# A change to a kernel

A Trainium2 kernel in raw Bass. Each change is traced through the code before it is run; then its result is given, and at the end why.

## The inputs

From the reference program:

~~~python
kernel_name = 'mk_cond_resid_d4_seqx_r2_c711b4'
~~~

The reference program's inputs, by name, type and shape:

~~~text
x: float32 [2, 2048, 512]
itok_B_0_63: int32 [2]
itok_B_0_7: int32 [2]
itok_B_0_8: int32 [2]
itok_B_0_3: int32 [2]
L0_cond_W: float32 [64, 512, 512]
L0_cond_b: float32 [64, 512]
L1_cond_wi: float32 [2048, 512]
L1_cond_wo: float32 [512, 2048]
L1_cond_common_wi_a: float32 [16, 512]
L1_cond_common_wi_b: float32 [2048, 16]
L1_cond_common_wo_a: float32 [16, 2048]
L1_cond_common_wo_b: float32 [512, 16]
L1_cond_experts_wi_a: float32 [8, 16, 512]
L1_cond_experts_wi_b: float32 [8, 2048, 16]
L1_cond_experts_wo_a: float32 [8, 16, 2048]
L1_cond_experts_wo_b: float32 [8, 512, 16]
L2_cond_W1: float32 [10, 512, 128]
L2_cond_b1: float32 [10, 128]
L2_cond_W2: float32 [10, 128, 512]
L2_cond_b2: float32 [10, 512]
L2_cond_gamma: float32 [10, 512]
L2_cond_beta: float32 [10, 512]
L3_cond_lora_A: float32 [4, 16, 512]
L3_cond_lora_B: float32 [4, 512, 16]
L3_cond_lang_embed: float32 [4, 512]
~~~

## The kernel

This version passes the check below. Parts that the changes do not touch are left out, as marked.

~~~python
from contextlib import ExitStack
import concourse.bass as bass
from concourse import mybir
F32 = mybir.dt.float32
F16 = mybir.dt.float16
I32 = mybir.dt.int32
ALU = mybir.AluOpType
ACT = mybir.ActivationFunctionType
P = 128
D = 512
F = 2048
NB = 2
T = 512
GROUPS = 8
PASSES = GROUPS + 1
HALF = T // 2
QUARTER = T // 4
PER_SEQ = GROUPS // NB
DC = D // P
FC = F // P
RANK = 16
R2 = 2 * RANK
R6 = 3 * R2
W0_SCALE = 64.0
HIDDEN_SCALE = 16.0
WO_SCALE = 64.0
LORA_ALPHA = 2.0
WI_B_SCALE = 4.0
WI_A_SCALE = LORA_ALPHA * HIDDEN_SCALE / WI_B_SCALE
WO_B_SCALE = 4.0
WO_A_SCALE = LORA_ALPHA * WO_SCALE / WO_B_SCALE
W1_SCALE = 32.0
W2_SCALE = 16.0
A3_SCALE = 64.0
B3_SCALE = 64.0
LN_EPS = 1e-5
STAGE_SLOTS = 6
HIDDEN_SLOTS = 3
SUM_SLOTS = 2
WARM_UPS = 20
SMALL_LOADS = 16 * (4 * NB - 1)
B2_AT, GAMMA_AT, BETA_AT, B1_AT, VEC2 = 0, DC, 2 * DC, 3 * DC, 3 * DC + 1
# ... lines 43 to 61 left out
def build(nc, x, ids, w0, b0, wi, wo, wi_a, wi_b, wo_a, wo_b, w1, w2, vec2, a3, b3, emb, out):
# ... lines 63 to 68 left out
    with ctx:
        def sb(name, shape, dt=F32):
            return ctx.enter_context(nc.sbuf_tensor(name, shape, dt))
        def sem(name):
            return ctx.enter_context(nc.semaphore(name))
# ... lines 74 to 91 left out
        x2 = sb("x2", [P, DC, T])
        x23_h, x23_l = (sb(f"x23_{p}", [P, DC, T], F16) for p in "hl")
# ... lines 94 to 99 left out
        rstd = sb("rstd", [P, T])
        low_s = sb("low_s", [R6, T], F16)
        b0_s = sb("b0_s", [P, NB, DC])
        vec2_s = sb("vec2_s", [P, NB, VEC2])
        emb_s = sb("emb_s", [P, NB, DC])
# ... lines 105 to 109 left out
        acc = [ctx.enter_context(nc.psum_tensor(f"acc{m}", [P, T], F32)) for m in range(DC)]
        hid = [ctx.enter_context(nc.psum_tensor(f"hid{m}", [P, T], F32)) for m in range(2)]
        side = ctx.enter_context(nc.psum_tensor("side", [P, T], F32))
        merge = ctx.enter_context(nc.psum_tensor("merge", [P, T], F32))
        l0_bank = [hid[0], hid[1], hid[0], hid[1]]
        whole = (slice(0, T), side, [side])
        half = (slice(0, HALF), side, [side])
        parts = [(slice(0, QUARTER), hid[0], [acc[0], acc[1], side]),
                 (slice(QUARTER, HALF), hid[1], [acc[2], acc[3], merge])]
        def merge_bank(b, u):
            return side if b == 0 and u % 2 else merge
        b0_in = sem("b0_in")
        small_in = sem("small_in")
# ... lines 123 to 131 left out
        down_done = sem("down_done")
        stat_done = [sem(f"stat_done{n}") for n in range(2)]
        low_done = sem("low_done")
        lora_done = sem("lora_done")
# ... lines 136 to 138 left out
        hid_high = sem("hid_high")
        x2_high = sem("x2_high")
        up_full = sem("up_full")
        adapted = sem("adapted")
        total_high = [sem(f"total_high{n}") for n in range(2)]
        squared = sem("squared")
        std_done = sem("std_done")
        scaled = sem("scaled")
        x3_high = sem("x3_high")
        low_high = sem("low_high")
        out_biased = sem("out_biased")
        plain_high = sem("plain_high")
        a3_high = sem("a3_high")
        merged_high = sem("merged_high")
# ... lines 153 to 159 left out
        x2_full = sem("x2_full")
        x2_low = sem("x2_low")
        up_low = sem("up_low")
        y_full = sem("y_full")
        summed = [sem(f"summed{n}") for n in range(2)]
        total_low = [sem(f"total_low{n}") for n in range(2)]
        centred = sem("centred")
        rstd_done = sem("rstd_done")
        normed = sem("normed")
        x3_full = sem("x3_full")
        x3_low = sem("x3_low")
        low_low = sem("low_low")
        out_ready = sem("out_ready")
# ... lines 173 to 198 left out
            def chosen(n, rows):
                return [sp.value_load(ids_s[0:1, NB * n + b:NB * n + b + 1], min_val=0, max_val=rows - 1)
                        for b in range(NB)]
# ... lines 202 to 224 left out
            def load_x(s):
                sp.wait_ge(x_low, DC * s)
                sp.dma_start(x_in[:, :, :], x[s]).then_inc(x_loaded, 16)
            def store(t, group, first, where):
                cols = where[0]
                for m in range(DC):
                    sp.wait_ge(out_ready, DC * t + m + 1)
                    sp.dma_start(out[group, :, m, first:first + cols.stop - cols.start], o[:, m, cols])\
                        .then_inc(stored, 16)
# ... lines 234 to 271 left out
        def _(pool):
            pool.memset(ident[:, :], 0.0).then_inc(const_set, 1)
            pool.memset(ones[:, :], 1.0 / D).then_inc(const_set, 1)
            pool.memset(eps[:, :], LN_EPS).then_inc(const_set, 1)
            pool.wait_ge(const_set, 1)
            pool.affine_select(out=ident[:, :], in_=ident[:, :], compare_op=ALU.not_equal, fill=1.0,
                               base=0, pattern=[[-1, P]], channel_multiplier=1).then_inc(const_set, 1)
            for item in order:
                if item[0] == "w":
                    _, b, u = item
                    n = 2 * FC * b + u
                    pool.wait_ge(merged_high, n + 1)
                    src = wsum[:, n % SUM_SLOTS, :]
                    high, low = ((w[:, u // 2].rearrange("p c f -> p (c f)") if u % 2 == 0 else v[:, u // 2, :])
                                 for w, v in ((wi_h, wo_h), (wi_l, wo_l)))
                    pool.tensor_tensor(low, src, high, ALU.subtract).then_inc(merged_low, 1)
        @block.tensor
        def _(pe):
            def three(dst, weights, data, first=True, last=True):
                (wh, wl), (xh, xl) = weights, data
                pe.matmul(dst, wh, xh, start=first, stop=False)
                pe.matmul(dst, wh, xl, start=False, stop=False)
                return pe.matmul(dst, wl, xh, start=False, stop=last)
# ... lines 295 to 348 left out
            def adapter_down(t, b, m, where):
                if m == 0:
                    pe.wait_ge(up_full, 2 * t + 2)
                    pe.wait_ge(up_low, t + 1)
                    pe.wait_ge(tile_done, at["W2", b, 0] + 1)
                if m >= len(where[2]):
                    pe.wait_ge(adapted, DC * t + m - len(where[2]) + 1)
                d = slice(m * P, (m + 1) * P)
                cols, bank = where[0], where[2][m % len(where[2])]
                three(bank[:, cols], (w2_h[:, b, d], w2_l[:, b, d]), (up_h[:, cols], up_l[:, cols]))\
                    .then_inc(down_done, 1)
            def statistic(t, n, where):
                pe.wait_ge(total_low[n], t + 1)
                cols, bank = where[:2]
                pe.matmul(bank[:, cols], ones[:, :], total_h[:, cols], start=True, stop=False)
                pe.matmul(bank[:, cols], ones[:, :], total_l[:, cols], start=False, stop=True).then_inc(stat_done[n], 1)
            def lora_low(t, b, where):
                pe.wait_ge(x3_high, DC * t + DC)
                pe.wait_ge(x3_low, DC * t + DC)
                pe.wait_ge(a3_low, b + 1)
                cols, bank = where[:2]
                for c in range(DC):
                    pe.matmul(bank[0:R2, cols], a3_s[:, b, c, :], x23_h[:, c, cols], start=c == 0, stop=False)
                    last = pe.matmul(bank[0:R2, cols], a3_s[:, b, c, :], x23_l[:, c, cols], start=False,
                                     stop=c == DC - 1)
                last.then_inc(low_done, 1)
            def lora_up(t, b, m, where):
                if m == 0:
                    pe.wait_ge(low_high, 2 * t + 2)
                    pe.wait_ge(low_low, t + 1)
                    pe.wait_ge(tile_done, at["B3", b, 0] + 1)
                if m >= len(where[2]):
                    pe.wait_ge(out_biased, DC * t + m - len(where[2]) + 1)
                d = slice(m * P, (m + 1) * P)
                cols, bank = where[0], where[2][m % len(where[2])]
                pe.matmul(bank[:, cols], b3_s[:, b, d], low_s[:, cols], start=True, stop=True)\
                    .then_inc(lora_done, 1)
            def first_product(s, b, k, cols, prep):
                if k == 0:
                    pe.wait_ge(x1_low, DC * s + DC)
# ... lines 389 to 411 left out
            def step(s, b, prep, tail=None, tail_b=None, cols=whole[0], x_pass=None, x_cols=whole[0]):
                t = s - 1
                if tail:
                    for m in range(DC):
                        layer0(s, b, m, cols, s if x_pass is None else x_pass, x_cols)
                        if prep:
                            merge_lora(b, m)
                    adapter_up(t, tail_b, tail)
                else:
                    first_layer0(b)
                for k in range(FC + 2):
                    if k < FC:
                        first_product(s, b, k, cols, prep)
                    if k == 0 and not tail:
                        merge_lora(b, 3)
                    if prep and k < FC - 2:
                        merge_lora(b, 2 * k + 4)
                    if tail:
                        if k in (1, 2, 3):
                            adapter_down(t, tail_b, (0, 1, 3)[k - 1], tail)
                        if k in (5, 8):
                            statistic(t, (k - 5) // 3, tail)
                        if k == 13:
                            lora_low(t, tail_b, tail)
                        if k in (14, 15):
                            lora_up(t, tail_b, 2 * (k - 14), tail)
                    if k >= 2:
                        second_product(s, b, k - 2, cols, prep, tail)
                    if prep and k < FC - 2:
                        merge_lora(b, 2 * k + 5)
                    if tail:
                        if k == 2:
                            adapter_down(t, tail_b, 2, tail)
                        if k in (14, 15):
                            lora_up(t, tail_b, 2 * (k - 14) + 1, tail)
# ... lines 447 to 465 left out
            for n in range(2):
                for h in range(2):
                    statistic(t + h, n, parts[h])
            for h in range(2):
                lora_low(t + h, b, parts[h])
            for h in range(2):
                for m in range(DC):
                    lora_up(t + h, b, m, parts[h])
        @block.scalar
        def _(act):
            def high_plain(item):
                n = at[item]
                if item[0] == "W0":
                    act.wait_ge(eye_added, DC * item[1] + item[2] + 1)
                else:
                    act.wait_ge(stage_in[n % STAGE_SLOTS], 16 * (n // STAGE_SLOTS + 1))
                scale, src, high, _, _ = plain_tile(item)
                act.activation(high, src, ACT.Copy, scale=scale).then_inc(plain_high, 1)
            def high_a3(b):
                act.wait_ge(small_in, SMALL_LOADS)
                act.activation(a3_s[:, b, :, 0:RANK], a3_in[:, b, :, :], ACT.Copy, scale=A3_SCALE)\
                    .then_inc(a3_high, 1)
            def high_merged(b, u):
                n = 2 * FC * b + u
                act.wait_ge(tile_done, at["w", b, u] + 1)
                high = wi_h[:, u // 2].rearrange("p c f -> p (c f)") if u % 2 == 0 else wo_h[:, u // 2, :]
                act.activation(high, wsum[:, n % SUM_SLOTS, :], ACT.Copy).then_inc(merged_high, 1)
            def split_x(s):
                act.wait_ge(x_loaded, 16 * s)
                for c in range(DC):
                    act.activation(x_h[:, c, :], x_in[:, c, :], ACT.Copy).then_inc(x_high, 1)
            def high_x2(t, where):
                cols = where[0]
                for m in range(DC):
                    act.wait_ge(x2_full, DC * t + m + 1)
                    act.activation(x23_h[:, m, cols], x2[:, m, cols], ACT.Copy).then_inc(x2_high, 1)
            def leave_layer0(s, b, m, banks, cols):
                act.wait_ge(l0_done, DC * s + m + 1)
                act.activation(x1[:, m, cols], banks[m][:, cols], ACT.Identity, bias=b0_s[:, b, m:m + 1],
                               scale=1.0 / W0_SCALE).then_inc(x1_full, 1)
            def adapter_relu(t, b, where):
                act.wait_ge(up_done, t + 1)
                cols, bank = where[:2]
                for dst in (up, up_h):
                    act.activation(dst[:, cols], bank[:, cols], ACT.Relu, bias=vec2_s[:, b, B1_AT:B1_AT + 1],
                                   scale=1.0 / W1_SCALE).then_inc(up_full, 1)
            def high_hidden(s, k, cols):
                act.wait_ge(hid_done, FC * s + k + 1)
                if k >= HIDDEN_SLOTS:
                    act.wait_ge(chunk_done, (FC - 1) * s + k - HIDDEN_SLOTS + 1)
                act.activation(hid_h[:, k % HIDDEN_SLOTS, cols], hid[k % 2][:, cols], ACT.Relu).then_inc(hid_high, 1)
            def leave_adapter(t, b, m, where):
                act.wait_ge(down_done, DC * t + m + 1)
                cols, bank = where[0], where[2][m % len(where[2])]
                act.activation(y[:, m, cols], bank[:, cols], ACT.Identity, bias=vec2_s[:, b, B2_AT + m:B2_AT + m + 1],
                               scale=1.0 / W2_SCALE).then_inc(adapted, 1)
            def high_total(t, n, where):
                cols = where[0]
                act.wait_ge(summed[n], 3 * t + 3)
                act.activation(total_h[:, cols], total[:, cols], ACT.Copy).then_inc(total_high[n], 1)
            def square(t, group, where):
                cols = where[0]
                act.wait_ge(stored, 16 + 16 * DC * group)
                for m in range(DC):
                    act.wait_ge(centred, DC * t + m + 1)
                    act.activation(o[:, m, cols], y[:, m, cols], ACT.Square).then_inc(squared, 1)
            def std(t, where):
                cols, bank = where[:2]
                act.wait_ge(stat_done[1], t + 1)
                act.activation(rstd[:, cols], bank[:, cols], ACT.Sqrt, bias=eps[:, :]).then_inc(std_done, 1)
            def scale_and_shift(t, b, where):
                cols = where[0]
                for m in range(DC):
                    act.wait_ge(normed, DC * t + m + 1)
                    act.activation(y[:, m, cols], y[:, m, cols], ACT.Identity,
                                   bias=vec2_s[:, b, BETA_AT + m:BETA_AT + m + 1],
                                   scale=vec2_s[:, b, GAMMA_AT + m:GAMMA_AT + m + 1]).then_inc(scaled, 1)
            def high_x3(t, where):
                cols = where[0]
                for m in range(DC):
                    act.wait_ge(x3_full, DC * t + m + 1)
                    act.activation(x23_h[:, m, cols], y[:, m, cols], ACT.Copy).then_inc(x3_high, 1)
            def high_low_rank(t, where):
                cols, bank = where[:2]
                act.wait_ge(low_done, t + 1)
                for first in (0, 2 * R2):
                    act.activation(low_s[first:first + R2, cols], bank[0:R2, cols], ACT.Copy).then_inc(low_high, 1)
            def leave_lora(t, b, m, where):
                cols, bank = where[0], where[2][m % len(where[2])]
                act.wait_ge(lora_done, DC * t + m + 1)
                act.activation(o[:, m, cols], bank[:, cols], ACT.Identity, bias=emb_s[:, b, m:m + 1],
                               scale=1.0 / (A3_SCALE * B3_SCALE)).then_inc(out_biased, 1)
            def plain(b, k):
                for item in plan[PER_SEQ * b, k]:
                    if item[0] == "B3":
                        high_a3(item[1])
                    if item[0] != "w":
                        high_plain(item)
            def step(s, b, prep, tail=None, tail_b=None, cols=whole[0], more=True):
                t = s - 1
                if tail:
                    high_x2(t, tail)
                    for m in range(DC):
                        leave_layer0(s, b, m, l0_bank, cols)
                        if prep:
                            high_merged(b, m)
                    adapter_relu(t, tail_b, tail)
                else:
                    high_merged(b, 0)
                    for m in range(DC):
                        leave_layer0(s, b, m, acc, cols)
                    high_merged(b, 1)
                    high_merged(b, 2)
                for k in range(FC):
                    high_hidden(s, k, cols)
                    if k == 0 and not tail:
                        high_merged(b, 3)
                    if prep and k < FC - 2:
                        high_merged(b, 2 * k + 4)
                    if tail:
                        if k in (1, 2, 3):
                            leave_adapter(t, tail_b, (0, 1, 3)[k - 1], tail)
                        if k in (3, 6):
                            high_total(t, (k - 3) // 3, tail)
                        if k == 5:
                            square(t, t, tail)
                        if k == 8:
                            std(t, tail)
                        if k == 9:
                            scale_and_shift(t, tail_b, tail)
                        if k == 10:
                            high_x3(t, tail)
                        if k == 13:
                            high_low_rank(t, tail)
                        if k in (14, 15):
                            leave_lora(t, tail_b, 2 * (k - 14), tail)
                    if prep and k < FC - 2:
                        high_merged(b, 2 * k + 5)
                    if tail:
                        if k == 2:
                            leave_adapter(t, tail_b, 2, tail)
                        if k in (14, 15):
                            leave_lora(t, tail_b, 2 * (k - 14) + 1, tail)
                    if prep and (PER_SEQ * b, k) in plan:
                        plain(b, k)
                    if k == 13 and more:
                        split_x(s + 1)
# ... lines 613 to 631 left out
                high_x2(t + h, parts[h])
            for h in range(2):
                adapter_relu(t + h, b, parts[h])
            for h in range(2):
                for m in range(DC):
                    leave_adapter(t + h, b, m, parts[h])
            for h in range(2):
                high_total(t + h, 0, parts[h])
            for h in range(2):
                square(t + h, t, parts[h])
            for h in range(2):
                high_total(t + h, 1, parts[h])
            for h in range(2):
                std(t + h, parts[h])
            for h in range(2):
                scale_and_shift(t + h, b, parts[h])
            for h in range(2):
                high_x3(t + h, parts[h])
            for h in range(2):
                high_low_rank(t + h, parts[h])
            for h in range(2):
                for m in range(DC):
                    leave_lora(t + h, b, m, parts[h])
        @block.vector
        def _(dve):
            def add_eye(item):
                _, b, c = item
                n = at[item]
                dve.wait_ge(stage_in[n % STAGE_SLOTS], 16 * (n // STAGE_SLOTS + 1))
                part = stage[:, n % STAGE_SLOTS, c * P:(c + 1) * P]
                dve.tensor_tensor(part, part, ident[:, :], ALU.add).then_inc(eye_added, 1)
            def low_plain(item):
                dve.wait_ge(plain_high, plain_at[item] + 1)
                scale, src, high, low, rows = plain_tile(item)
                dve.scalar_tensor_tensor(low[rows], src[rows], scale, high[rows], ALU.mult, ALU.subtract)\
                    .then_inc(tile_done, 1)
            def low_a3(b):
                dve.wait_ge(a3_high, b + 1)
                dve.scalar_tensor_tensor(a3_s[:, b, :, RANK:R2], a3_in[:, b, :, :], A3_SCALE, a3_s[:, b, :, 0:RANK],
                                         ALU.mult, ALU.subtract).then_inc(a3_low, 1)
            def sum_unit(b, u):
                n = 2 * FC * b + u
                slot = at["w", b, u]
                dve.wait_ge(stage_in[slot % STAGE_SLOTS], 16 * (slot // STAGE_SLOTS + 1))
                dve.wait_ge(merge_done, n + 1)
                if n >= SUM_SLOTS:
                    dve.wait_ge(merged_low, n - SUM_SLOTS + 1)
                dve.scalar_tensor_tensor(wsum[:, n % SUM_SLOTS, :], stage[:, slot % STAGE_SLOTS, :],
                                         HIDDEN_SCALE if u % 2 == 0 else WO_SCALE, merge_bank(b, u)[:, :],
                                         ALU.mult, ALU.add).then_inc(tile_done, 1)
            def split_x(s):
                for c in range(DC):
                    dve.wait_ge(x_high, DC * s + c + 1)
                    dve.tensor_tensor(x_l[:, c, :], x_in[:, c, :], x_h[:, c, :], ALU.subtract).then_inc(x_low, 1)
            def leave_layer1(t, m, done, where):
                cols = where[0]
                dve.wait_ge(acc_done, done)
                dve.scalar_tensor_tensor(x2[:, m, cols], acc[m][:, cols], 1.0 / (HIDDEN_SCALE * WO_SCALE),
                                         x1[:, m, cols], ALU.mult, ALU.add).then_inc(x2_full, 1)
            def low_x2(t, m, where):
                cols = where[0]
                dve.wait_ge(x2_high, DC * t + m + 1)
                dve.tensor_tensor(x23_l[:, m, cols], x2[:, m, cols], x23_h[:, m, cols], ALU.subtract)\
                    .then_inc(x2_low, 1)
# ... lines 696 to 701 left out
            def low_hidden(s, k, cols):
                slot = k % HIDDEN_SLOTS
                dve.wait_ge(hid_high, FC * s + k + 1)
                dve.scalar_tensor_tensor(hid_l[:, slot, cols], hid[k % 2][:, cols], 0.0, hid_h[:, slot, cols],
                                         ALU.max, ALU.subtract).then_inc(hid_low, 1)
            def adapter_low(t, where):
                cols = where[0]
                dve.wait_ge(up_full, 2 * t + 2)
                dve.tensor_tensor(up_l[:, cols], up[:, cols], up_h[:, cols], ALU.subtract).then_inc(up_low, 1)
            def add_x2(t, m, where):
                cols = where[0]
                dve.wait_ge(adapted, DC * t + m + 1)
                dve.tensor_tensor(y[:, m, cols], y[:, m, cols], x2[:, m, cols], ALU.add).then_inc(y_full, 1)
            def add_chunk(t, n, m, where):
                cols = where[0]
                src, ready = ((y, y_full), (o, squared))[n]
                dve.wait_ge(ready, DC * t + m + 1)
                if m == 1:
                    so_far = src[:, 0, cols]
                else:
                    so_far = total[:, cols]
                    dve.wait_ge(summed[n], 3 * t + m - 1)
                dve.tensor_tensor(total[:, cols], so_far, src[:, m, cols], ALU.add).then_inc(summed[n], 1)
            def low_total(t, n, where):
                cols = where[0]
                dve.wait_ge(total_high[n], t + 1)
                dve.tensor_tensor(total_l[:, cols], total[:, cols], total_h[:, cols], ALU.subtract)\
                    .then_inc(total_low[n], 1)
            def centre(t, where):
                cols, bank = where[:2]
                dve.wait_ge(stat_done[0], t + 1)
                for m in range(DC):
                    dve.tensor_tensor(y[:, m, cols], y[:, m, cols], bank[:, cols], ALU.subtract).then_inc(centred, 1)
            def invert(t, where):
                cols = where[0]
                dve.wait_ge(std_done, t + 1)
                dve.reciprocal(rstd[:, cols], rstd[:, cols]).then_inc(rstd_done, 1)
            def normalise(t, where):
                cols = where[0]
                dve.wait_ge(rstd_done, t + 1)
                for m in range(DC):
                    dve.tensor_tensor(y[:, m, cols], y[:, m, cols], rstd[:, cols], ALU.mult).then_inc(normed, 1)
            def add_x3(t, where):
                cols = where[0]
                for m in range(DC):
                    dve.wait_ge(scaled, DC * t + m + 1)
                    dve.tensor_tensor(y[:, m, cols], y[:, m, cols], x2[:, m, cols], ALU.add).then_inc(x3_full, 1)
            def low_x3(t, where):
                cols = where[0]
                for m in range(DC):
                    dve.wait_ge(x3_high, DC * t + m + 1)
                    dve.tensor_tensor(x23_l[:, m, cols], y[:, m, cols], x23_h[:, m, cols], ALU.subtract)\
                        .then_inc(x3_low, 1)
            def low_low_rank(t, where):
                cols, bank = where[:2]
                dve.wait_ge(low_high, 2 * t + 2)
                dve.tensor_tensor(low_s[R2:2 * R2, cols], bank[0:R2, cols], low_s[0:R2, cols], ALU.subtract)\
                    .then_inc(low_low, 1)
            def add_out(t, m, where):
                cols = where[0]
                dve.wait_ge(out_biased, DC * t + m + 1)
                dve.tensor_tensor(o[:, m, cols], o[:, m, cols], y[:, m, cols], ALU.add).then_inc(out_ready, 1)
            def plain(b, k):
                for item in plan[PER_SEQ * b, k]:
                    if item[0] == "W0":
                        add_eye(item)
                    if item[0] == "B3":
                        low_a3(item[1])
                    if item[0] != "w":
                        low_plain(item)
            def step(s, b, prep, tail=None, cols=whole[0], more=True):
                t = s - 1
                if tail:
                    for m in range(DC):
                        leave_layer1(t, m, DC * t + m + 1, tail)
                    for m in range(DC):
                        low_x2(t, m, tail)
                        if prep:
                            sum_unit(b, m)
                        split_x1(s, m, cols)
                else:
                    sum_unit(b, 0)
                    for m in range(DC):
                        split_x1(s, m, cols)
                    sum_unit(b, 1)
                    sum_unit(b, 2)
                for k in range(FC):
                    if k == 0 and not tail:
                        sum_unit(b, 3)
                    if prep and k < FC - 2:
                        sum_unit(b, 2 * k + 4)
                    low_hidden(s, k, cols)
                    if tail:
                        if k == 0:
                            adapter_low(t, tail)
                        if k in (2, 3):
                            for m in (2 * k - 4, 2 * k - 3):
                                add_x2(t, m, tail)
                                if m:
                                    add_chunk(t, 0, m, tail)
                        if k == 5:
                            centre(t, tail)
                        if k == 6:
                            for m in range(1, DC):
                                add_chunk(t, 1, m, tail)
                        if k in (4, 7):
                            low_total(t, (k - 4) // 3, tail)
                        if k == 8:
                            invert(t, tail)
                        if k == 9:
                            normalise(t, tail)
                        if k == 10:
                            add_x3(t, tail)
                        if k == 11:
                            low_x3(t, tail)
                        if k == 13:
                            low_low_rank(t, tail)
                        if k == 14:
                            add_out(t, 0, tail)
                        if k == 15:
                            for m in range(1, DC):
                                add_out(t, m, tail)
                    if prep and k < FC - 2:
                        sum_unit(b, 2 * k + 5)
                    if prep and (PER_SEQ * b, k) in plan:
                        plain(b, k)
                    if k == 13 and more:
                        split_x(s + 1)
            dve.memset(hid_h[:, 0, :], 0.0).then_inc(warm_set, 1)
            dve.wait_ge(const_set, 4)
            for c, item in enumerate(plan[0, -1][:DC]):
                add_eye(item)
                dve.wait_ge(x_high, c + 1)
                dve.tensor_tensor(x_l[:, c, :], x_in[:, c, :], x_h[:, c, :], ALU.subtract).then_inc(x_low, 1)
                low_plain(item)
            for item in plan[0, -1][DC:2 * DC]:
                low_plain(item)
            step(0, 0, True)
            with dve.Fori(1, PER_SEQ) as s:
                step(s, 0, False, whole)
            step(PER_SEQ, 1, True, whole)
            with dve.Fori(PER_SEQ + 1, GROUPS - 1) as s:
                step(s, 1, False, whole)
            step(GROUPS - 1, 1, False, whole, half[0], False)
            step(GROUPS, 1, False, half, half[0], False)
            t = PASSES - 1
            for h in range(2):
                for m in range(DC):
                    leave_layer1(t + h, m, DC * t + m + 1, parts[h])
            for h in range(2):
                for m in range(DC):
                    low_x2(t + h, m, parts[h])
            for h in range(2):
                adapter_low(t + h, parts[h])
            for h in range(2):
                for m in range(DC):
                    add_x2(t + h, m, parts[h])
                    if m:
                        add_chunk(t + h, 0, m, parts[h])
            for h in range(2):
                low_total(t + h, 0, parts[h])
            for h in range(2):
                centre(t + h, parts[h])
            for h in range(2):
                for m in range(1, DC):
                    add_chunk(t + h, 1, m, parts[h])
            for h in range(2):
                low_total(t + h, 1, parts[h])
            for h in range(2):
                invert(t + h, parts[h])
                normalise(t + h, parts[h])
            for h in range(2):
                add_x3(t + h, parts[h])
            for h in range(2):
                low_x3(t + h, parts[h])
            for h in range(2):
                low_low_rank(t + h, parts[h])
            for h in range(2):
                for m in range(DC):
                    add_out(t + h, m, parts[h])
def kernel(x, itok_B_0_63, itok_B_0_7, itok_B_0_8, itok_B_0_3, L0_cond_W, L0_cond_b, L1_cond_wi, L1_cond_wo,
           L1_cond_common_wi_a, L1_cond_common_wi_b, L1_cond_common_wo_a, L1_cond_common_wo_b,
           L1_cond_experts_wi_a, L1_cond_experts_wi_b, L1_cond_experts_wo_a, L1_cond_experts_wo_b,
# ... lines 885 to 889 left out
    def lay(a, *order):
        return np.ascontiguousarray(np.transpose(a, order))
    def stacked(common, experts):
        both = [np.concatenate([common, e], axis=0) for e in experts]
        return np.ascontiguousarray(np.stack([np.concatenate([v] * 3, axis=0) for v in both]))
    def columns(v):
        return np.asarray(v).reshape(-1, DC, P).transpose(0, 2, 1)
# ... lines 897 to 921 left out
    args = [nc.dram_tensor(name, a.shape, mybir.dt.from_np(a.dtype), kind="ExternalInput").ap()
            for name, a in arrays.items()]
    out = nc.dram_tensor("out", (GROUPS, P, DC, T), F32, kind="ExternalOutput").ap()
# ... lines 925 to 928 left out
~~~

## The check

Each version is built for the chip and then run in the instruction-level simulator with its race detector on. The run must end, and the outputs must be finite and agree with the reference within bounds. A version can fail by a data race, a semaphore race, a deadlock, NaN or inf, wrong values, a read of memory that it has not written, or a refusal by the build. The simulator fills memory that was never written with NaN and refuses most reads of bytes that still belong to an earlier tile.

## Change 1, to the kernel above

~~~diff
--- before.py
+++ after.py
@@ -139,14 +139,14 @@
         hid_high = sem("hid_high")
         x2_high = sem("x2_high")
         up_full = sem("up_full")
-        adapted = sem("adapted")
+        y_started = sem("y_started")
+        x2_shifted = sem("x2_shifted")
         total_high = [sem(f"total_high{n}") for n in range(2)]
         squared = sem("squared")
         std_done = sem("std_done")
-        scaled = sem("scaled")
         x3_high = sem("x3_high")
         low_high = sem("low_high")
-        out_biased = sem("out_biased")
+        out_started = sem("out_started")
         plain_high = sem("plain_high")
         a3_high = sem("a3_high")
         merged_high = sem("merged_high")
@@ -352,7 +352,7 @@
                     pe.wait_ge(up_low, t + 1)
                     pe.wait_ge(tile_done, at["W2", b, 0] + 1)
                 if m >= len(where[2]):
-                    pe.wait_ge(adapted, DC * t + m - len(where[2]) + 1)
+                    pe.wait_ge(y_full, DC * t + m - len(where[2]) + 1)
                 d = slice(m * P, (m + 1) * P)
                 cols, bank = where[0], where[2][m % len(where[2])]
                 three(bank[:, cols], (w2_h[:, b, d], w2_l[:, b, d]), (up_h[:, cols], up_l[:, cols]))\
@@ -378,7 +378,7 @@
                     pe.wait_ge(low_low, t + 1)
                     pe.wait_ge(tile_done, at["B3", b, 0] + 1)
                 if m >= len(where[2]):
-                    pe.wait_ge(out_biased, DC * t + m - len(where[2]) + 1)
+                    pe.wait_ge(out_ready, DC * t + m - len(where[2]) + 1)
                 d = slice(m * P, (m + 1) * P)
                 cols, bank = where[0], where[2][m % len(where[2])]
                 pe.matmul(bank[:, cols], b3_s[:, b, d], low_s[:, cols], start=True, stop=True)\
@@ -466,11 +466,13 @@
             for n in range(2):
                 for h in range(2):
                     statistic(t + h, n, parts[h])
-            for h in range(2):
-                lora_low(t + h, b, parts[h])
-            for h in range(2):
-                for m in range(DC):
-                    lora_up(t + h, b, m, parts[h])
+            lora_low(t, b, parts[0])
+            for m in range(DC - 1):
+                lora_up(t, b, m, parts[0])
+            lora_low(t + 1, b, parts[1])
+            lora_up(t, b, DC - 1, parts[0])
+            for m in range(DC):
+                lora_up(t + 1, b, m, parts[1])
         @block.scalar
         def _(act):
             def high_plain(item):
@@ -514,11 +516,18 @@
                 if k >= HIDDEN_SLOTS:
                     act.wait_ge(chunk_done, (FC - 1) * s + k - HIDDEN_SLOTS + 1)
                 act.activation(hid_h[:, k % HIDDEN_SLOTS, cols], hid[k % 2][:, cols], ACT.Relu).then_inc(hid_high, 1)
-            def leave_adapter(t, b, m, where):
-                act.wait_ge(down_done, DC * t + m + 1)
-                cols, bank = where[0], where[2][m % len(where[2])]
-                act.activation(y[:, m, cols], bank[:, cols], ACT.Identity, bias=vec2_s[:, b, B2_AT + m:B2_AT + m + 1],
-                               scale=1.0 / W2_SCALE).then_inc(adapted, 1)
+            def start_y(t, b, where):
+                cols = where[0]
+                for m in range(DC):
+                    act.wait_ge(x2_full, DC * t + m + 1)
+                    act.activation(y[:, m, cols], x2[:, m, cols], ACT.Identity,
+                                   bias=vec2_s[:, b, B2_AT + m:B2_AT + m + 1]).then_inc(y_started, 1)
+            def shift_x2(t, b, where):
+                cols = where[0]
+                for m in range(DC):
+                    act.wait_ge(x2_low, DC * t + m + 1)
+                    act.activation(x2[:, m, cols], x2[:, m, cols], ACT.Identity,
+                                   bias=vec2_s[:, b, BETA_AT + m:BETA_AT + m + 1]).then_inc(x2_shifted, 1)
             def high_total(t, n, where):
                 cols = where[0]
                 act.wait_ge(summed[n], 3 * t + 3)
@@ -533,13 +542,6 @@
                 cols, bank = where[:2]
                 act.wait_ge(stat_done[1], t + 1)
                 act.activation(rstd[:, cols], bank[:, cols], ACT.Sqrt, bias=eps[:, :]).then_inc(std_done, 1)
-            def scale_and_shift(t, b, where):
-                cols = where[0]
-                for m in range(DC):
-                    act.wait_ge(normed, DC * t + m + 1)
-                    act.activation(y[:, m, cols], y[:, m, cols], ACT.Identity,
-                                   bias=vec2_s[:, b, BETA_AT + m:BETA_AT + m + 1],
-                                   scale=vec2_s[:, b, GAMMA_AT + m:GAMMA_AT + m + 1]).then_inc(scaled, 1)
             def high_x3(t, where):
                 cols = where[0]
                 for m in range(DC):
@@ -550,11 +552,12 @@
                 act.wait_ge(low_done, t + 1)
                 for first in (0, 2 * R2):
                     act.activation(low_s[first:first + R2, cols], bank[0:R2, cols], ACT.Copy).then_inc(low_high, 1)
-            def leave_lora(t, b, m, where):
-                cols, bank = where[0], where[2][m % len(where[2])]
-                act.wait_ge(lora_done, DC * t + m + 1)
-                act.activation(o[:, m, cols], bank[:, cols], ACT.Identity, bias=emb_s[:, b, m:m + 1],
-                               scale=1.0 / (A3_SCALE * B3_SCALE)).then_inc(out_biased, 1)
+            def start_out(t, b, where):
+                cols = where[0]
+                for m in range(DC):
+                    act.wait_ge(x3_low, DC * t + m + 1)
+                    act.activation(y[:, m, cols], y[:, m, cols], ACT.Identity, bias=emb_s[:, b, m:m + 1])\
+                        .then_inc(out_started, 1)
             def plain(b, k):
                 for item in plan[PER_SEQ * b, k]:
                     if item[0] == "B3":
@@ -583,29 +586,24 @@
                     if prep and k < FC - 2:
                         high_merged(b, 2 * k + 4)
                     if tail:
-                        if k in (1, 2, 3):
-                            leave_adapter(t, tail_b, (0, 1, 3)[k - 1], tail)
+                        if k == 0:
+                            start_y(t, tail_b, tail)
+                        if k == 2:
+                            shift_x2(t, tail_b, tail)
                         if k in (3, 6):
                             high_total(t, (k - 3) // 3, tail)
                         if k == 5:
                             square(t, t, tail)
                         if k == 8:
                             std(t, tail)
-                        if k == 9:
-                            scale_and_shift(t, tail_b, tail)
                         if k == 10:
                             high_x3(t, tail)
                         if k == 13:
                             high_low_rank(t, tail)
-                        if k in (14, 15):
-                            leave_lora(t, tail_b, 2 * (k - 14), tail)
+                        if k == 12:
+                            start_out(t, tail_b, tail)
                     if prep and k < FC - 2:
                         high_merged(b, 2 * k + 5)
-                    if tail:
-                        if k == 2:
-                            leave_adapter(t, tail_b, 2, tail)
-                        if k in (14, 15):
-                            leave_lora(t, tail_b, 2 * (k - 14) + 1, tail)
                     if prep and (PER_SEQ * b, k) in plan:
                         plain(b, k)
                     if k == 13 and more:
@@ -632,26 +630,23 @@
                 high_x2(t + h, parts[h])
             for h in range(2):
                 adapter_relu(t + h, b, parts[h])
-            for h in range(2):
-                for m in range(DC):
-                    leave_adapter(t + h, b, m, parts[h])
-            for h in range(2):
-                high_total(t + h, 0, parts[h])
-            for h in range(2):
-                square(t + h, t, parts[h])
-            for h in range(2):
-                high_total(t + h, 1, parts[h])
+                start_y(t + h, b, parts[h])
+            high_total(t, 0, parts[0])
+            shift_x2(t, b, parts[0])
+            high_total(t + 1, 0, parts[1])
+            square(t, t, parts[0])
+            square(t + 1, t, parts[1])
+            high_total(t, 1, parts[0])
+            shift_x2(t + 1, b, parts[1])
+            high_total(t + 1, 1, parts[1])
             for h in range(2):
                 std(t + h, parts[h])
-            for h in range(2):
-                scale_and_shift(t + h, b, parts[h])
-            for h in range(2):
-                high_x3(t + h, parts[h])
-            for h in range(2):
-                high_low_rank(t + h, parts[h])
-            for h in range(2):
-                for m in range(DC):
-                    leave_lora(t + h, b, m, parts[h])
+            high_x3(t, parts[0])
+            start_out(t, b, parts[0])
+            high_x3(t + 1, parts[1])
+            high_low_rank(t, parts[0])
+            start_out(t + 1, b, parts[1])
+            high_low_rank(t + 1, parts[1])
         @block.vector
         def _(dve):
             def add_eye(item):
@@ -708,10 +703,12 @@
                 cols = where[0]
                 dve.wait_ge(up_full, 2 * t + 2)
                 dve.tensor_tensor(up_l[:, cols], up[:, cols], up_h[:, cols], ALU.subtract).then_inc(up_low, 1)
-            def add_x2(t, m, where):
-                cols = where[0]
-                dve.wait_ge(adapted, DC * t + m + 1)
-                dve.tensor_tensor(y[:, m, cols], y[:, m, cols], x2[:, m, cols], ALU.add).then_inc(y_full, 1)
+            def leave_adapter(t, m, where):
+                cols, bank = where[0], where[2][m % len(where[2])]
+                dve.wait_ge(down_done, DC * t + m + 1)
+                dve.wait_ge(y_started, DC * t + m + 1)
+                dve.scalar_tensor_tensor(y[:, m, cols], bank[:, cols], 1.0 / W2_SCALE, y[:, m, cols],
+                                         ALU.mult, ALU.add).then_inc(y_full, 1)
             def add_chunk(t, n, m, where):
                 cols = where[0]
                 src, ready = ((y, y_full), (o, squared))[n]
@@ -727,40 +724,42 @@
                 dve.wait_ge(total_high[n], t + 1)
                 dve.tensor_tensor(total_l[:, cols], total[:, cols], total_h[:, cols], ALU.subtract)\
                     .then_inc(total_low[n], 1)
-            def centre(t, where):
+            def centre(t, m, where):
                 cols, bank = where[:2]
-                dve.wait_ge(stat_done[0], t + 1)
-                for m in range(DC):
-                    dve.tensor_tensor(y[:, m, cols], y[:, m, cols], bank[:, cols], ALU.subtract).then_inc(centred, 1)
+                if m == 0:
+                    dve.wait_ge(stat_done[0], t + 1)
+                dve.tensor_tensor(y[:, m, cols], y[:, m, cols], bank[:, cols], ALU.subtract).then_inc(centred, 1)
             def invert(t, where):
                 cols = where[0]
                 dve.wait_ge(std_done, t + 1)
                 dve.reciprocal(rstd[:, cols], rstd[:, cols]).then_inc(rstd_done, 1)
-            def normalise(t, where):
-                cols = where[0]
-                dve.wait_ge(rstd_done, t + 1)
-                for m in range(DC):
-                    dve.tensor_tensor(y[:, m, cols], y[:, m, cols], rstd[:, cols], ALU.mult).then_inc(normed, 1)
-            def add_x3(t, where):
-                cols = where[0]
-                for m in range(DC):
-                    dve.wait_ge(scaled, DC * t + m + 1)
-                    dve.tensor_tensor(y[:, m, cols], y[:, m, cols], x2[:, m, cols], ALU.add).then_inc(x3_full, 1)
-            def low_x3(t, where):
-                cols = where[0]
-                for m in range(DC):
-                    dve.wait_ge(x3_high, DC * t + m + 1)
-                    dve.tensor_tensor(x23_l[:, m, cols], y[:, m, cols], x23_h[:, m, cols], ALU.subtract)\
-                        .then_inc(x3_low, 1)
+            def normalise(t, b, m, where):
+                cols = where[0]
+                if m == 0:
+                    dve.wait_ge(rstd_done, t + 1)
+                dve.scalar_tensor_tensor(y[:, m, cols], y[:, m, cols], vec2_s[:, b, GAMMA_AT + m:GAMMA_AT + m + 1],
+                                         rstd[:, cols], ALU.mult, ALU.mult).then_inc(normed, 1)
+            def add_x2(t, m, where):
+                cols = where[0]
+                dve.wait_ge(normed, DC * t + m + 1)
+                dve.wait_ge(x2_shifted, DC * t + m + 1)
+                dve.tensor_tensor(y[:, m, cols], y[:, m, cols], x2[:, m, cols], ALU.add).then_inc(x3_full, 1)
+            def low_x3(t, m, where):
+                cols = where[0]
+                dve.wait_ge(x3_high, DC * t + m + 1)
+                dve.tensor_tensor(x23_l[:, m, cols], y[:, m, cols], x23_h[:, m, cols], ALU.subtract)\
+                    .then_inc(x3_low, 1)
             def low_low_rank(t, where):
                 cols, bank = where[:2]
                 dve.wait_ge(low_high, 2 * t + 2)
                 dve.tensor_tensor(low_s[R2:2 * R2, cols], bank[0:R2, cols], low_s[0:R2, cols], ALU.subtract)\
                     .then_inc(low_low, 1)
-            def add_out(t, m, where):
-                cols = where[0]
-                dve.wait_ge(out_biased, DC * t + m + 1)
-                dve.tensor_tensor(o[:, m, cols], o[:, m, cols], y[:, m, cols], ALU.add).then_inc(out_ready, 1)
+            def leave_lora(t, m, where):
+                cols, bank = where[0], where[2][m % len(where[2])]
+                dve.wait_ge(lora_done, DC * t + m + 1)
+                dve.wait_ge(out_started, DC * t + m + 1)
+                dve.scalar_tensor_tensor(o[:, m, cols], bank[:, cols], 1.0 / (A3_SCALE * B3_SCALE), y[:, m, cols],
+                                         ALU.mult, ALU.add).then_inc(out_ready, 1)
             def plain(b, k):
                 for item in plan[PER_SEQ * b, k]:
                     if item[0] == "W0":
@@ -769,7 +768,7 @@
                         low_a3(item[1])
                     if item[0] != "w":
                         low_plain(item)
-            def step(s, b, prep, tail=None, cols=whole[0], more=True):
+            def step(s, b, prep, tail=None, tail_b=None, cols=whole[0], more=True):
                 t = s - 1
                 if tail:
                     for m in range(DC):
@@ -794,13 +793,14 @@
                     if tail:
                         if k == 0:
                             adapter_low(t, tail)
-                        if k in (2, 3):
-                            for m in (2 * k - 4, 2 * k - 3):
-                                add_x2(t, m, tail)
+                        if k in (1, 2, 3):
+                            for m in ((0,), (1, 2), (3,))[k - 1]:
+                                leave_adapter(t, m, tail)
                                 if m:
                                     add_chunk(t, 0, m, tail)
                         if k == 5:
-                            centre(t, tail)
+                            for m in range(DC):
+                                centre(t, m, tail)
                         if k == 6:
                             for m in range(1, DC):
                                 add_chunk(t, 1, m, tail)
@@ -809,18 +809,19 @@
                         if k == 8:
                             invert(t, tail)
                         if k == 9:
-                            normalise(t, tail)
+                            for m in range(DC):
+                                normalise(t, tail_b, m, tail)
                         if k == 10:
-                            add_x3(t, tail)
+                            for m in range(DC):
+                                add_x2(t, m, tail)
                         if k == 11:
-                            low_x3(t, tail)
+                            for m in range(DC):
+                                low_x3(t, m, tail)
                         if k == 13:
                             low_low_rank(t, tail)
-                        if k == 14:
-                            add_out(t, 0, tail)
-                        if k == 15:
-                            for m in range(1, DC):
-                                add_out(t, m, tail)
+                        if k in (14, 15):
+                            for m in (2 * k - 28, 2 * k - 27):
+                                leave_lora(t, m, tail)
                     if prep and k < FC - 2:
                         sum_unit(b, 2 * k + 5)
                     if prep and (PER_SEQ * b, k) in plan:
@@ -837,48 +838,74 @@
             for item in plan[0, -1][DC:2 * DC]:
                 low_plain(item)
             step(0, 0, True)
+            dve.wait_ge(small_in, SMALL_LOADS)
             with dve.Fori(1, PER_SEQ) as s:
-                step(s, 0, False, whole)
-            step(PER_SEQ, 1, True, whole)
+                step(s, 0, False, whole, 0)
+            step(PER_SEQ, 1, True, whole, 0)
             with dve.Fori(PER_SEQ + 1, GROUPS - 1) as s:
-                step(s, 1, False, whole)
-            step(GROUPS - 1, 1, False, whole, half[0], False)
-            step(GROUPS, 1, False, half, half[0], False)
-            t = PASSES - 1
-            for h in range(2):
-                for m in range(DC):
-                    leave_layer1(t + h, m, DC * t + m + 1, parts[h])
-            for h in range(2):
-                for m in range(DC):
-                    low_x2(t + h, m, parts[h])
-            for h in range(2):
-                adapter_low(t + h, parts[h])
-            for h in range(2):
-                for m in range(DC):
-                    add_x2(t + h, m, parts[h])
-                    if m:
-                        add_chunk(t + h, 0, m, parts[h])
-            for h in range(2):
-                low_total(t + h, 0, parts[h])
-            for h in range(2):
-                centre(t + h, parts[h])
-            for h in range(2):
-                for m in range(1, DC):
-                    add_chunk(t + h, 1, m, parts[h])
-            for h in range(2):
-                low_total(t + h, 1, parts[h])
-            for h in range(2):
-                invert(t + h, parts[h])
-                normalise(t + h, parts[h])
-            for h in range(2):
-                add_x3(t + h, parts[h])
-            for h in range(2):
-                low_x3(t + h, parts[h])
-            for h in range(2):
-                low_low_rank(t + h, parts[h])
-            for h in range(2):
-                for m in range(DC):
-                    add_out(t + h, m, parts[h])
+                step(s, 1, False, whole, 1)
+            step(GROUPS - 1, 1, False, whole, 1, half[0], False)
+            step(GROUPS, 1, False, half, 1, half[0], False)
+            t, b = PASSES - 1, NB - 1
+            p, q = parts
+            for m in range(DC):
+                leave_layer1(t, m, DC * t + m + 1, p)
+            for m in range(DC):
+                low_x2(t, m, p)
+            for m in range(DC):
+                leave_layer1(t + 1, m, DC * t + m + 1, q)
+            for m in range(DC):
+                low_x2(t + 1, m, q)
+            adapter_low(t, p)
+            for m in range(DC):
+                leave_adapter(t, m, p)
+                if m == 1:
+                    adapter_low(t + 1, q)
+                if m > 1:
+                    add_chunk(t, 0, m - 1, p)
+            for m in range(DC):
+                leave_adapter(t + 1, m, q)
+                if m == 0:
+                    add_chunk(t, 0, DC - 1, p)
+                if m == 2:
+                    low_total(t, 0, p)
+                if m > 1:
+                    add_chunk(t + 1, 0, m - 1, q)
+            centre(t, 0, p)
+            add_chunk(t + 1, 0, DC - 1, q)
+            for m in range(1, DC):
+                centre(t, m, p)
+            low_total(t + 1, 0, q)
+            for m in range(1, DC):
+                add_chunk(t, 1, m, p)
+                if m < DC - 1:
+                    centre(t + 1, m - 1, q)
+            for m in range(DC - 2, DC):
+                centre(t + 1, m, q)
+            low_total(t, 1, p)
+            for m in range(1, DC):
+                add_chunk(t + 1, 1, m, q)
+            invert(t, p)
+            low_total(t + 1, 1, q)
+            for m in range(DC):
+                normalise(t, b, m, p)
+            for m in range(DC):
+                add_x2(t, m, p)
+            invert(t + 1, q)
+            for m in range(DC):
+                low_x3(t, m, p)
+            for m in range(DC):
+                normalise(t + 1, b, m, q)
+            for m in range(DC):
+                add_x2(t + 1, m, q)
+            low_low_rank(t, p)
+            for m in range(DC):
+                low_x3(t + 1, m, q)
+            for m in range(DC):
+                leave_lora(t, m, p)
+            low_low_rank(t + 1, q)
+            for m in range(DC):
+                leave_lora(t + 1, m, q)
 def kernel(x, itok_B_0_63, itok_B_0_7, itok_B_0_8, itok_B_0_3, L0_cond_W, L0_cond_b, L1_cond_wi, L1_cond_wo,
            L1_cond_common_wi_a, L1_cond_common_wi_b, L1_cond_common_wo_a, L1_cond_common_wo_b,
            L1_cond_experts_wi_a, L1_cond_experts_wi_b, L1_cond_experts_wo_a, L1_cond_experts_wo_b,
~~~

### Trace

1. The hunks in order.
 - Semaphores: `adapted`, `scaled`, `out_biased` go; `y_started`, `x2_shifted`, `out_started` arrive.
 - PE `adapter_down` waits on `y_full`, `lora_up` on `out_ready`.
 - PE epilogue: `lora_low(t+1)` moves before the last `lora_up` of part 0.
 - ACT: `leave_adapter`, `scale_and_shift`, `leave_lora` go; `start_y` (x2 to y), `shift_x2` (x2 in place), `start_out` (y in place) arrive, with step and epilogue placements.
 - DVE: `leave_adapter`, `normalise` with gamma and `leave_lora` by `scalar_tensor_tensor`, and `add_x2`; a `small_in` wait; a rewritten epilogue.

2. Algebra. y = x2 + b2 + bank/W2_SCALE; centred; times gamma times rstd; plus x2 + beta; plus emb; plus bank/(A3·B3). The old order gave the same sums, so values agree. `high_x3` reads y before `start_out` adds emb, and `low_x3` must too: `start_out` waits `x3_low >= DC*t+m+1`, which follows both `high_x3` and `low_x3` of chunk m. Closed.

3. Is x2 shifted only after its readers? Readers of unshifted x2: `high_x2` (ACT), `low_x2` (DVE), `start_y` (ACT). `shift_x2` waits `x2_low >= DC*t+m+1`; `low_x2` itself waits `x2_high`, so both are complete. `start_y` and `shift_x2` are both on ACT: the read of x2 by `start_y` at k=0, the write by `shift_x2` at k=2. ACT is strict FIFO, and between them stand `high_hidden`s. Is a same-engine write after read ordered? Likely the earlier read is streamed before the later instruction starts writing. Independently, at k=2 `high_hidden(s,2)` waits only on PE. DVE `leave_adapter(m)` waits `y_started`, but `shift_x2` does not depend on it. In a steady step only program order stands between the two; likely the element-wise same-shape access leaves the later writer behind the reader.

4. x2 rewrite by the next step: `leave_layer1(t+1)` writes x2 after DVE's own `add_x2` of the prior t, the last x2 reader, with `x3_full` incremented; `low_x3` waited `x3_high`, which waits `x3_full`. `shift_x2` itself was awaited through `x2_shifted`. Ordered.

5. y rewrite by `start_y(t)` at the next step. Last readers of y at t-1 are DVE `leave_lora`, which completes with `out_ready` at DC*t. Formerly `leave_adapter` waited on `down_done`. Now `start_y(t,m)` waits `x2_full >= DC*t+m+1`, incremented by DVE `leave_layer1(t,m)`, issued in the next step after all `leave_lora(t-1)` on DVE. DVE is strict FIFO, with completion in order: `leave_layer1` completes after `leave_lora(t-1,3)`. Between them no explicit wait, but the later instruction's completion semaphore on a FIFO engine covers the earlier. Also PE at `lora_up` m=3 waits only `out_ready` up to m=... `where[2]` of length 1: m=3 waits DC*t+3. The old form had `add_out` read y and `start` by `down_done` chains; old `leave_adapter` write to y relied on a similar chain. For ACT's own order: `start_out(t-1)` precedes.

6. Semaphore values of `out_started` etc. in steady steps: DC per pass, group t: `DC*t+m+1`. In the epilogue t=8: `start_y(8)`, `start_y(9)` in order, `x2_shifted` 8 then 9, `out_started` 8 then 9. DVE increments `y_full`: `leave_adapter(8,·)` all before 9's. `centred`: is that in order? The epilogue issues `centre(t,0..3)` all before `centre(t+1,0)`: the loop with `add_chunk(t,1,m)` emits centre(t+1,0) at m=1, (t+1,1) at m=2, then 2 and 3. In order. `summed[0]`: adds (t,1),(t,2) in the first loop for m=2,3; (t,3) at m=0 of the second; (t+1,1),(t+1,2) at m=2,3; (t+1,3) after. In order. `summed[1]` likewise.

7. `total` as buffer: cols 0..127 for p, 128..255 for q, disjoint. For p: n=0 total, `low_total(t,0)` reads it, then `add_chunk(t,1,1)` overwrites. `high_total(t,0)` on ACT read it before `low_total`, through `total_high`. `total_h` rewritten by `high_total(t,1)`: PE `statistic(t,0)` read it; `summed[1]` needs `squared`, `squared` needs `centred`, `centred` needs `stat_done[0]`. `total_l` likewise. Ordered.

8. Deadlock in the epilogue. ACT: `high_x2(8)`, `high_x2(9)` (order of the first loop), `adapter_relu(8)`, `start_y(8)`, `adapter_relu(9)`, `start_y(9)`, `high_total(8,0)`, `shift_x2(8)`, `high_total(9,0)`, squares, `high_total(8,1)`, `shift_x2(9)`, `high_total(9,1)`, stds, `high_x3(8)`, `start_out(8)`, `high_x3(9)`, `high_low_rank(8)`, `start_out(9)`, `high_low_rank(9)`. DVE: layer1/low_x2 of p, then q; `adapter_low(8)`; `leave_adapter(8,0)`, (8,1), then `adapter_low(9)`. PE's `adapter_down` order is in unprinted lines; if by h then m, with three banks, `adapter_down(8,3)` waits `y_full >= 33`, that is `leave_adapter(8,0)`: met. `adapter_down(9,0)` waits `up_low >= 10`: `adapter_low(9)`, met. DVE `leave_adapter(8,2)` needs `down_done` 35; that is met. If part 1's `adapter_down` were interleaved, the printed lines do not tell.
 `statistic` on PE: (8,0),(9,0),(8,1),(9,1). DVE `centre(8,0)` needs `stat_done[0] >= 9`; `low_total(8,0)` is issued before, and ACT `high_total(8,0)` needs `summed[0] >= 27`: `add_chunk(8,0,3)` sits at m=0 of the second loop, before `low_total` at m=2. Met. ACT `square(8)` waits `centred`; before it stands `high_total(9,0)`, which needs `summed[0] >= 30`, issued after `centre(8,0)`. `centre(8,0)` needs no later ACT. Met. `low_total(9,0)` needs `high_total(9,0)`. Met. `add_chunk(8,1,1)` waits `squared >= 34`; squares of 8 need `centred` 36, all issued. `add_chunk(8,1,2..3)`: same. `low_total(8,1)` needs `high_total(8,1)`, which follows `square(9)` on ACT, needing `centred` 40: all issued before. Met. `add_chunk(9,1)` fine. `invert(8)` needs `std(8)`, after `high_total(9,1)`, which needs `summed[1] >= 30`: issued before `invert(8)`. Then `statistic(8,1)`: `total_low[1] >= 9`, met. ACT `std(9)` precedes `high_x3(8)` and needs `statistic(9,1)`, needing `low_total(9,1)`, issued after `invert(8)`. Met. `low_x3(8)` needs `high_x3(8)`, after `std(9)`. Met. `start_out(8)` needs `low_x3(8)`. `low_low_rank(8)` needs `high_low_rank(8)`, which follows `high_x3(9)`, needing `add_x2(9)`: issued before. PE `lora_low(8)` needs `x3_low` 36. Met. `low_x3(9)`, then `leave_lora(8,m)`: PE `lora_up(8,0..2)`, `lora_low(9)` needs `x3_low` 40: issued. `lora_up(8,3)` after, waiting `out_ready >= 33`. Met. `low_low_rank(9)` follows `leave_lora(8,3)`; ACT `start_out(9)`, `high_low_rank(9)` need `low_done` 10. Met.

9. PSUM banks in the epilogue. Part 0: stats and low in hid[0], adapter in acc[0], acc[1], side. Part 1: hid[1], acc[2], acc[3], merge. PE writing acc[0] while DVE still reads acc[0] by `leave_layer1(8)`? `adapter_down` waits `up_low >= 9`, after all `leave_layer1` on DVE. `leave_layer1(9, m)` reads acc[m] as well, also before `adapter_low(8)` on DVE. `lora_up(8,0)` on acc[0]: prior reader `leave_adapter(8,3)`, earlier by far. `lora_low(9)` on hid[1] after `std(9)`. Ordered.

10. Steady PE order. `adapter_down(t,2)` uses `side`, waits `y_full >= DC*t+2`: `leave_adapter(t,1)` on DVE at k=2. PE at k=2: down(1), second_product(0), down(2). DVE at k=2: `low_hidden(2)` then leave 1, 2. PE's down(2) follows `leave_adapter(1)`, which needs `y_started` from ACT k=0. PE k=3: `first_product(3)` then down(3), needing `leave_adapter(2)`. Met. `lora_up` at k=14: m=0, then 1 waiting `out_ready` DC*t+1: DVE k=14 after `low_hidden(14)`, issued. Formerly ACT. DVE `leave_lora(1)` at k=14 needs PE's m=1, after `second_product(12)`, needing `hid_low(12)`. Met. `lora_low` at k=13 overwrites `side`; last read by `std`. ACT k=12 `start_out` needs `low_x3`, at DVE k=11. ACT k=2 `shift_x2` needs x2_low. No cycle.

11. o buffer. `leave_lora` now writes o on DVE; previously ACT wrote it. Earlier accesses: `square` writes (ACT), `add_chunk(n=1)` reads (DVE). The stat chain orders it. `square` waits `stored`, the store reads after `out_ready`. `square` in the epilogue `stored >= 16+16*DC*t` unchanged. Good.

12. vec2_s, emb_s reads. Gamma read by DVE: `dve.wait_ge(small_in, SMALL_LOADS)` added. ACT reads vec2/emb as before; `high_a3` waits `small_in` in step 0's plan. `small_in` counts 16*(4*NB-1)=112; final value only. The wait precedes `Fori`.

13. Legality: `scalar_tensor_tensor` with bank as sole PSUM input, SBUF second, both [P,cols], start partition 0. `normalise` has two SBUF inputs and a pointer scalar, all at partition 0. Same-engine RAW: `normalise` reads rstd after `rstd_done`; `add_x2` waits `normed`. `normalise` m reads y written by `centre`: no direct wait, but `squared`, `std` on ACT waited `centred`, carrying it. `centre` reads y written by `leave_adapter`: `add_chunk` waited `y_full`, then stat chain. `start_out` reads y from `add_x2` via `x3_low`. `leave_lora` reads y through `out_started`. Closed.

14. Loss of `stat_done` order for `centre(t+1,0)`: m==0 waits >= t+2. Closed.

15. Forecast. No fault appeared. The riskiest new access is `start_y` over y, closed by `act.wait_ge(x2_full, DC * t + m + 1)` behind DVE's in-order `leave_lora`; next is `shift_x2`, held behind `low_x2` by `x2_low`. A pass is expected, with residual doubt on FIFO-carried orders and unprinted lines.

Verdict before the run: it passes the check (chance of passing: 79 in 100).

### Result

The version passed the check.

## Why change 1 passed

A near version deadlocked:

~~~text
DeadlockException: Deadlock detected!
simulate(): machine quiescent with 18 timeline(s) still parked — deadlock:
  core 0 I-4506: parked on SemWait { wait: SyncWait { sync_type: semaphore, id: 137, ant_name: Some("low_high"), wait_mode: sem_ge_imm, wait_value: Some(18), wait_reg: None }, receive_overhead_ns: 12 }
  core 0 I-5702: parked on SemWait { wait: SyncWait { sync_type: semaphore, id: 161, ant_name: Some("x3_low"), wait_mode: sem_ge_imm, wait_value: Some(37), wait_reg: None }, receive_overhead_ns: 8 }
[cut]
~~~

From that version to this one:

~~~diff
--- before.py
+++ after.py
@@ -642,9 +642,10 @@
             for h in range(2):
                 std(t + h, parts[h])
-            for h in range(2):
-                high_x3(t + h, parts[h])
-                start_out(t + h, b, parts[h])
-            for h in range(2):
-                high_low_rank(t + h, parts[h])
+            high_x3(t, parts[0])
+            start_out(t, b, parts[0])
+            high_x3(t + 1, parts[1])
+            high_low_rank(t, parts[0])
+            start_out(t + 1, b, parts[1])
+            high_low_rank(t + 1, parts[1])
         @block.vector
         def _(dve):
~~~

The place most easily broken is the last pass's hand-off between ACT and DVE, where `t` is 8. DVE issues `low_low_rank(t, p)` before any `low_x3(t + 1, m, q)`. The first waits `low_high` at 2·8+2 = 18, and only `high_low_rank(t, parts[0])` brings it there. `start_out(t + 1, b, parts[1])` waits `x3_low` from 4·9+1 = 37, which the first `low_x3` of part 1 supplies.

The near version put both `start_out` calls ahead of both `high_low_rank` calls. Its message shows both unmet values: I-4506 parked on `low_high` 18, I-5702 on `x3_low` 37. In the printed code only ACT's `start_out` waits `x3_low` at 37. Two instructions wait `low_high` at 18, DVE's `low_low_rank` and PE's first `lora_up` of part 0, and the cut message does not say which one I-4506 is. The cycle follows from the code: DVE's `low_low_rank` stands ahead of the `low_x3` that `start_out` needs, and `start_out` stands ahead of the `high_low_rank` that `low_low_rank` needs. The Trainium skill's page on PSUM calls the ScalarE and VectorE queues strict FIFO, so a queue stopped at a wait goes no further.

In this version `high_low_rank(t, parts[0])` stands before `start_out(t + 1, b, parts[1])`. It needs `low_done` 9, which follows `x3_low` 36, and DVE's part 0 `low_x3` calls are already issued. `high_x3(t + 1, parts[1])`, ahead of it on ACT, needs only `add_x2(t + 1, m, q)`, which DVE issues before `low_low_rank(t, p)`. The wait at 18 is met, and part 1 follows.

The trace in hindsight. Step 8 decided it: "`low_low_rank(8)` needs `high_low_rank(8)`, which follows `high_x3(9)`, needing `add_x2(9)`: issued before" is the order that the near version broke.

One clause there is false: "`start_out(9)`, `high_low_rank(9)` need `low_done` 10". `start_out(9)` waits `x3_low` 37 to 40; only `high_low_rank(9)` waits `low_done` 10. Step 1 gives the new place of PE's `lora_low(t+1)` but not the direction of the move: before the change it already stood ahead of every `lora_up`, and it moved behind the first three of part 0.

Step 15 named `start_y` and `shift_x2` as riskiest and left this hand-off out.

Step 8 assumed the unprinted `adapter_down` order of the last pass, and step 12 the left-out plan. The simulator pass settles both doubts for the simulator, and also the FIFO-carried order of step 5 as its race detector sees it. On a chip: not run.

To carry over. When two parts of a last pass are interleaved on two in-order engines, pair each wait with its producer and check that neither producer is queued behind the other engine's unmet wait.
